# A change to a kernel

A Trainium2 kernel in raw Bass. Each change is traced through the code before it is run; then its result is given, and at the end why.

## The inputs

From the reference program:

~~~python
kernel_name = 'mk_adj_ffn_d1_adj_r2_494dba'
_drawn_inputs = setup_inputs
def setup_inputs(seed: int=0):
    np.random.seed(seed)
    _w = jnp.asarray
    def _rec_inputs():
        import jax
        import jax.numpy as jnp
        _gk = jax.random.key(seed)
        x = -0.0002928 + 1 * jax.random.normal(jax.random.fold_in(_gk, 1), (32, 256, 256), jnp.float32)
        _a = jax.random.bernoulli(jax.random.fold_in(_gk, 2), 0.0625, (32, 256, 256))
        adj = _a.astype(jnp.int32)
        return (x, adj)
    x, adj = _rec_inputs()
    def _L0_gnn_setup():
        import jax, jax.numpy as jnp
        import numpy as np
        NEG_SLOPE = 0.2
        key = jax.random.key(seed)
        k1, k2, k3, k4, k5 = jax.random.split(key, 5)
        B, N, H = (8, 512, 256)
        node_features = jax.random.normal(k1, (B, N, H), dtype=jnp.float32)
        adjacency_matrix = jax.random.randint(k2, (B, N, N), 0, 2, dtype=jnp.int32)
        scale = 1.0 / np.sqrt(2 * H)
        attn_w_src = jax.random.uniform(k3, (H,), jnp.float32, -scale, scale)
        attn_w_dst = jax.random.uniform(k4, (H,), jnp.float32, -scale, scale)
        attn_b = jax.random.uniform(k5, (1,), jnp.float32, -scale, scale)
        return {'node_features': node_features, 'adjacency_matrix': adjacency_matrix, 'attn_w_src': attn_w_src, 'attn_w_dst': attn_w_dst, 'attn_b': attn_b}
    _L0_gnn_all = _L0_gnn_setup()
    _L0_gnn_in = {k: v for k, v in _L0_gnn_all.items() if k in ('attn_w_src', 'attn_w_dst', 'attn_b')}
    del _L0_gnn_all
    def _L0_ffn_setup():
        import jax, jax.numpy as jnp
        import numpy as np
        H = 256
        FF = 4 * H
        E = 8
        K = 2
        B, S = (4, 2048)
        key = jax.random.key(seed)
        ks = jax.random.split(key, 4)
        s = 0.02
        return {'x': jax.random.normal(ks[0], (B, S, H), dtype=jnp.float32), 'Wg': jax.random.normal(ks[1], (H, E), dtype=jnp.float32) * s, 'bg': jnp.zeros((E,), dtype=jnp.float32), 'W1': jax.random.normal(ks[2], (E, H, FF), dtype=jnp.float32) * s, 'b1': jnp.zeros((E, FF), dtype=jnp.float32), 'W2': jax.random.normal(ks[3], (E, FF, H), dtype=jnp.float32) * s, 'b2': jnp.zeros((E, H), dtype=jnp.float32)}
    _L0_ffn_all = _L0_ffn_setup()
    _L0_ffn_in = {k: v for k, v in _L0_ffn_all.items() if k in ('Wg', 'bg', 'W1', 'b1', 'W2', 'b2')}
    del _L0_ffn_all
    return {'x': x, 'adj': adj, 'L0_gnn_attn_w_src': _L0_gnn_in['attn_w_src'], 'L0_gnn_attn_w_dst': _L0_gnn_in['attn_w_dst'], 'L0_gnn_attn_b': _L0_gnn_in['attn_b'], 'L0_ffn_Wg': _L0_ffn_in['Wg'], 'L0_ffn_bg': _L0_ffn_in['bg'], 'L0_ffn_W1': _L0_ffn_in['W1'], 'L0_ffn_b1': _L0_ffn_in['b1'], 'L0_ffn_W2': _L0_ffn_in['W2'], 'L0_ffn_b2': _L0_ffn_in['b2']}
def setup_inputs(seed=0):
    import zlib
    import numpy as np
    out = dict(_drawn_inputs(seed))
    spreads = {'L0_ffn_bg': (0.0, 0.1), 'L0_ffn_b1': (0.0, 0.35), 'L0_ffn_b2': (0.0, 0.1)}
    factors = {}
    for name, (base, spread) in spreads.items():
        noise = np.random.default_rng([zlib.crc32(name.encode()), seed]).standard_normal(out[name].shape)
        drawn = base * np.exp(spread * noise) if base else spread * noise
        out[name] = jnp.asarray(drawn.astype(out[name].dtype))
    for name, factor in factors.items():
        out[name] = (out[name] * factor).astype(out[name].dtype)
    return out
~~~

## The kernel

This version passes the check below. Parts that the changes do not touch are left out, as marked.

~~~python
from contextlib import ExitStack
import concourse.bass as bass
from concourse import mybir
F32 = mybir.dt.float32
F16 = mybir.dt.float16
BF16 = mybir.dt.bfloat16
I32 = mybir.dt.int32
ALU = mybir.AluOpType
ACT = mybir.ActivationFunctionType
AX = mybir.AxisListType
P = 128
GRAPHS = 32
N = 256
H = 256
E = 8
FF = 1024
RB = N // P
KT = H // P
FT = FF // P
# ... lines 20 to 23 left out
TILES = (2 * TOKENS) // TILE + E - 1
REGION = TOKENS + TILE
NULL_BASE = E * REGION
WORDS = H + 4
EPS = 1e-5
# ... lines 29 to 41 stand in the diff
        self.i = unit * m + o
    def back(self, n):
        return At(self.unit, self.m, self.o - n)
    def slot(self, n):
        return self.o % n
    def turn(self, n):
        return (self.unit // n) * self.m + self.o // n
    def within(self, n):
        return not isinstance(self.i, int) or 0 <= self.i < n
    def past(self, n):
        return not isinstance(self.i, int) or self.i >= n
def capped(value, n):
    return min(value, n) if isinstance(value, int) else value
def build_gat_moe(nc, x, adj, w_src, w_dst, attn_b, w_gate, b_gate, w1, b1, w2, b2, out):
# ... lines 56 to 62 left out
    with ctx:
        def sb(name, shape, dt):
            return ctx.enter_context(nc.sbuf_tensor(name, shape, dt))[tuple(slice(0, n) for n in shape)]
        def sem(name):
            return ctx.enter_context(nc.semaphore(name))
        ctx.enter_context(nc.allow_non_contiguous_dma(reason="a few small vectors"))
        ctx.enter_context(nc.allow_low_precision(reason="places are whole numbers below 2^24"))
        W = sb("W", [P, E * 4 * HALF], F16)
        arena_at = [4 * 4 * HALF]
        def arena(words, dt=F32):
            a = arena_at[0]
            arena_at[0] += 2 * words
            assert arena_at[0] <= E * 4 * HALF
            v = W[:, a:a + 2 * words]
            return v if dt == F16 else v.bitcast(dt)
        xb = [arena(RB * H).rearrange("p (r h) -> p r h", r=RB) for _ in range(8)]
        adjb = [arena(RB * N, I32).rearrange("p (r n) -> p r n", r=RB) for _ in range(4)]
        nf = [arena(RB * (H + 2)).rearrange("p (r h) -> p r h", r=RB) for _ in range(4)]
        nfT = [arena(KT * N).rearrange("p (k n) -> p k n", k=KT) for _ in range(2)]
        noedge = [arena(RB * N // 2, BF16).rearrange("p (r n) -> p r n", r=RB) for _ in range(2)]
        diag = [arena(RB * P).rearrange("p (j n) -> p j n", j=RB) for _ in range(2)]
# ... lines 84 to 90 stand in the diff
        row_region = sb("row_region", [P, 2 * COLS * WORDS], F32)
        rowbuf = row_region[:, :].rearrange("p (c w) -> p c w", w=WORDS)
        x2 += [sb(f"x2_{i}", [P, RB, H], F32) for i in range(2)]
# ... lines 94 to 102 left out
        yout = [sb(f"yout{i}", [P, SUB, H], F32) for i in range(2)]
        place_tok = [sb(f"place_tok{i}", [P, SUB], I32) for i in range(2)]
        place_w = [sb(f"place_w{i}", [P, SUB], F32) for i in range(2)]
# ... lines 106 to 111 stand in the diff
        minus_eye = sb("minus_eye", [P, RB, N], F32)
        rank = sb("rank", [P, COLS, E], F32)
        expert_no = sb("expert_no", [P, E + 1], F32)
        tile_no = sb("tile_no", [P, TILES], F32)
# ... lines 116 to 121 left out
        b1_rows = sb("b1_rows", [E * FT, P], F32)
        b1T = sb("b1T", [P, E * FT], F32)
# ... lines 124 to 136 stand in the diff
        rm = sb("rm", [P, RB], F32)
        ebias = [sb(f"ebias{i}", [P, 2, RB], F32) for i in range(2)]
# ... lines 139 to 144 left out
        top1 = sb("top1", [P, COLS], F32)
        top2 = sb("top2", [P, COLS], F32)
        rank1 = sb("rank1", [P, COLS], F32)
# ... lines 148 to 150 left out
        gate_w1 = sb("gate_w1", [P, COLS], F32)
# ... lines 152 to 161 left out
        past = e1_both[:, 0:TILES * (E + 1)].rearrange("p (t e) -> p t e", e=E + 1)
        tile_e = sb("tile_e", [P, TILES], F32)
        tile_rank = sb("tile_rank", [P, TILES], F32)
        tile_b = sb("tile_b", [P, TILES], F32)
# ... lines 166 to 168 left out
        bank = [ctx.enter_context(nc.psum_tensor(f"bank{i}", [P, 512], F32)) for i in range(4)]
        o_ps = ctx.enter_context(nc.psum_tensor("o_ps", [P, RB, 512], F32))
# ... lines 171 to 184 stand in the diff
        h_ps = [b[:, :].rearrange("p (f n) -> p f n", f=2) for b in h_ps]
        y_ps = [o_ps[:, i, :].rearrange("p (s h) -> p s h", s=SUB) for i in range(2)]
# ... lines 187 to 192 left out
        vconst_done = sem("vconst_done")
        trash_zeroed = sem("trash_zeroed")
        b1_turned = sem("b1_turned")
# ... lines 196 to 202 stand in the diff
        ad_ready = sem("ad_ready")
        ad_copied = sem("ad_copied")
        diag_ready = sem("diag_ready")
        mask_ready = sem("mask_ready")
# ... lines 207 to 215 stand in the diff
        xn_ready = sem("xn_ready")
# ... lines 217 to 219 left out
        logits_copied = sem("logits_copied")
# ... lines 221 to 224 left out
        place_steps = sem("place_steps")
# ... lines 226 to 242 left out
        added = sem("added")
# ... lines 244 to 257 stand in the diff
                tick(At(U, k // U, k % U))
# ... lines 259 to 273 left out
        def _(sp):
# ... lines 275 to 281 left out
            def load_adj(g):
                if g.within(GRAPHS):
                    if g.past(4):
                        sp.wait_ge(mask_ready, g.i - 3)
                    settle(sp, "sp")
                    sp.dma_start(adjb[g.slot(4)], adj_rows[bass.ds(g.i, 1)].rearrange("g p r n -> (g p) r n"))\
                        .then_inc(adj_in[g.slot(4)], 16)
            def store_x2(g):
                if g.within(GRAPHS):
                    sp.wait_ge(x2_steps, 3 * (g.i + 1))
                    settle(sp, "sp")
                    sp.dma_start(out_rows[bass.ds(g.i, 1)].rearrange("g p r h -> (g p) r h"), x2[g.slot(4)])\
                        .then_inc(x2_stored[g.slot(4)], 16)
            def load_w(q):
                if q >= 2:
                    sp.wait_ge(w_lo, q - 1)
                src = w1_rows if q % 2 == 0 else w2_rows
                sp.dma_start(stage[q % 2][:, :].rearrange("p (k f) -> p k f", k=KT if q % 2 == 0 else FT),
                             src[q // 2]).then_inc(w_in[q % 2], 16)
# ... lines 301 to 310 left out
            sp.dma_start(b1_rows[:, :], b1.rearrange("e (t p) -> (e t) p", p=P)).then_inc(vectors_in, 16)
# ... lines 312 to 323 stand in the diff
                    sp.wait_ge(vconst_done, 1)
                    sp.dma_start(out[TOKENS:TOKENS + TRASH, :], template[:, 0, 0:H]).then_inc(trash_zeroed, 16)
                if isinstance(k.i, int) and k.i == GRAPHS + 2:
                    sp.wait_ge(const_steps, CONSTS)
# ... lines 328 to 332 left out
            sp.wait_ge(plan_steps, PLAN)
# ... lines 334 to 358 left out
        def _(pool):
            done = [0]
            def const(ins):
                done[0] += 1
                ins.then_inc(const_steps, 1)
                pool.wait_ge(const_steps, done[0])
            const(nc.gpsimd.memset(ident[:, :], 0.0))
# ... lines 366 to 371 stand in the diff
            for i in range(4):
                const(nc.gpsimd.memset(nf[i][:, :, H:H + 1], 1.0))
# ... lines 374 to 391 left out
            pool.wait_ge(vconst_done, 1)
            const(nc.gpsimd.iota(template[:, 0, H:H + 1].bitcast(I32), pattern=[[0, 1]], base=TOKENS,
                                 channel_multiplier=1))
# ... lines 395 to 420 stand in the diff
                    pool.wait_ge(place_steps, PLACE * (g.turn(BATCH) + 1))
                    settle(pool, "pool")
                    for r in range(RB):
                        c = RB * g.slot(8) + r
                        for places in (slot_1, slot_2):
                            nc.gpsimd.indirect_dma_start(rows, bass.IndirectOffsetOnAxis(ap=places[:, c:c + 1], axis=0),
                                                         rowbuf[:, c, :], None).then_inc(scatter_done[g.slot(8)], 16)
            def free(g):
                if g.within(GRAPHS):
# ... lines 430 to 439 stand in the diff
                pool.wait_ge(s, 16 * GRAPHS // 4)
            pool.wait_ge(trash_zeroed, 16)
            def step(t):
# ... lines 443 to 453 left out
                if t.within(TILES):
                    pool.wait_ge(xr_in[t.slot(2)], 16 * (t.turn(2) + 1))
# ... lines 456 to 460 left out
        def _(sc):
            nc_act = nc.scalar.activation
            def exps(g):
# ... lines 464 to 495 stand in the diff
                    if g.past(2):
                        sc.wait_ge(logits_ready, g.i - 1)
                    nc_act(xnT[g.slot(2)], xnT_ps, ACT.Copy).then_inc(xnT_copied, 1)
            def gate(b):
                sc.wait_ge(choose_steps, CHOOSE * (b + 1))
                nc_act(gate_e[:, :], gate_e[:, :], ACT.Exp).then_inc(gate_exp, 1)
            def split_hi(q):
                sc.wait_ge(w_in[q % 2], 16 * (q // 2 + 1))
                if q // 2 >= 4:
                    sc.wait_ge(plan_steps, PLAN)
                    for s in x2_stored:
                        sc.wait_ge(s, 16 * GRAPHS // 4)
# ... lines 508 to 520 stand in the diff
            sc.wait_ge(passed["act"], 1)
            ticks(sc, tick)
            for q in range(4):
                split_hi(q)
            def x_hi(t):
                if t.within(TILES):
                    sc.wait_ge(xT_ready, t.i + 1)
                    if t.past(2):
                        sc.wait_ge(hidden_ready, 4 * (t.i - 1))
                    nc_act(xTh[t.slot(2)][:, :, :], xT_ps, ACT.Copy).then_inc(xT_hi, 1)
            def silu(t):
                if t.within(TILES):
                    e = sc.value_load(tile_expert[0:1, bass.ds(t.i, 1)], min_val=0, max_val=E - 1)
                    for j in range(4):
# ... lines 535 to 538 left out
                        for f in range(2):
                            ins = nc_act(act[j % 2][:, f, :], h_ps[j][:, f, :], ACT.Silu,
                                         bias=b1T[:, bass.ds(e * FT + 2 * j + f, 1)], scale=1.0 / WSCALE)
                        ins.then_inc(silu_ready, 1)
            def weigh(t):
                if t.within(TILES):
# ... lines 545 to 548 left out
                    for s in range(SUB):
                        nc_act(yout[t.slot(2)][:, s, :], ysum[t.slot(2)][:, s, :], ACT.Copy,
                               scale=place_w[t.slot(2)][:, s:s + 1]).then_inc(yout_ready, 1)
            sc.wait_ge(b1_ready, 1)
            sc.wait_ge(plan_steps, PLAN)
            nc_act(gate_e[:, 0:1], ones[:, 0:1], ACT.Silu).then_inc(passed["act"], 1)
# ... lines 555 to 562 left out
            steps(sc, step)
        @block.vector
# ... lines 565 to 577 stand in the diff
            def stats1(g):
                if g.within(GRAPHS):
                    dve.wait_ge(x_in[g.slot(8)], 16 * (g.turn(8) + 1))
                    if g.past(1):
                        dve.wait_ge(stats1_steps, 4 * g.i)
                    for r in range(RB):
# ... lines 584 to 593 stand in the diff
                    if g.past(1):
                        dve.wait_ge(stats2_steps, 4 * g.i)
# ... lines 596 to 634 stand in the diff
                    if g.past(2):
                        dve.wait_ge(scores_ready, g.i - 1)
                    v.tensor_tensor(noedge[g.slot(2)], adjb[g.slot(4)], minus_eye[:, :, :], ALU.is_equal)\
                        .then_inc(mask_ready, 1)
# ... lines 639 to 649 stand in the diff
                n = [0]
                def link(ins):
                    n[0] += 1
                    ins.then_inc(rowmax_steps, 1)
                    dve.wait_ge(rowmax_steps, 5 * g.i + n[0])
                a = ad[g.slot(2)][:, :, 0]
                dve.wait_ge(ad_copied, g.i + 1)
                dve.wait_ge(scores_ready, g.i + 1)
# ... lines 658 to 661 left out
                if g.past(2):
                    dve.wait_ge(exp_ready, 4 * (g.i - 1))
                link(v.tensor_tensor(ebias[g.slot(2)][:, 0, :], a, rm[:, :], ALU.subtract))
                link(v.scalar_tensor_tensor(out=ebias[g.slot(2)][:, 1, :], in0=a, scalar=SLOPE, in1=rm[:, :],
# ... lines 666 to 676 stand in the diff
                    if g.past(1):
                        dve.wait_ge(x2_steps, 3 * g.i)
                    v.reciprocal(rinv[:, :], o_ps[:, :, H]).then_inc(x2_steps, 1)
                    dve.wait_ge(x2_steps, 3 * g.i + 1)
                    if g.past(4):
                        dve.wait_ge(x2_stored[g.slot(4)], 16 * g.turn(4))
                    if g.past(4):
                        dve.wait_ge(xn_ready, 2 * (g.i - 3))
                    for r in range(RB):
                        v.scalar_tensor_tensor(out=x2[g.slot(4)][:, r, :], in0=o_ps[:, r, 0:H], scalar=rinv[:, r:r + 1],
                                               in1=xb[g.slot(8)][:, r, :], op0=ALU.mult, op1=ALU.add)\
                            .then_inc(x2_steps, 1)
            def copy_logits(g):
                if g.within(GRAPHS):
                    dve.wait_ge(logits_ready, g.i + 1)
                    c = RB * g.slot(BATCH)
                    v.tensor_tensor(lg[:, c:c + RB, :], lg_ps, bg_sb[:, :, :], ALU.add).then_inc(logits_copied, 1)
            def over_experts(a):
                return a.unsqueeze(2).to_broadcast((P, COLS, E))
            def choose(b):
                n = [0]
                def link(ins):
                    n[0] += 1
                    ins.then_inc(choose_steps, 1)
                    dve.wait_ge(choose_steps, CHOOSE * b + n[0])
# ... lines 702 to 713 left out
                link(v.tensor_tensor(hit[:, :, :], hit[:, :, :], rank[:, :, :], ALU.mult))
                link(v.tensor_reduce(rank2[:, :], hit[:, :, :], AX.X, ALU.max))
# ... lines 716 to 722 stand in the diff
                def link(ins):
                    n[0] += 1
                    ins.then_inc(place_steps, 1)
                    dve.wait_ge(place_steps, PLACE * b + n[0])
# ... lines 727 to 738 left out
                link(v.reciprocal(gate_w1[:, :], gate_w1[:, :]))
                link(v.tensor_tensor(rowbuf[:, mine, H + 1], gate_e[:, :], gate_w1[:, :], ALU.mult))
# ... lines 741 to 765 stand in the diff
                n[0] += 1
                ins.then_inc(plan_steps, 1)
                dve.wait_ge(plan_steps, n[0])
# ... lines 769 to 787 left out
            link(v.tensor_tensor(past[:, :, :], past[:, :, :], over_tiles(coef[:, :], E + 1), ALU.mult))
            link(v.tensor_reduce(tile_b[:, :], past[:, :, :], AX.X, ALU.add))
# ... lines 790 to 796 stand in the diff
                a = w_at(q // 2, 2 * (q % 2))
                v.scalar_tensor_tensor(out=W[:, a + HALF:a + 2 * HALF], in0=stage[q % 2][:, :], scalar=WSCALE,
                                       in1=W[:, a:a + HALF], op0=ALU.mult, op1=ALU.subtract).then_inc(w_lo, 1)
# ... lines 800 to 852 left out
        def _(pe):
# ... lines 854 to 857 left out
            def turn_nf(g):
                if g.within(GRAPHS):
# ... lines 860 to 862 left out
                    for r in range(RB):
                        for k in range(KT):
                            ins = tp(nfT_ps[:, k, r * P:(r + 1) * P], nf[g.slot(4)][:, r, k * P:(k + 1) * P],
                                     ident[:, :])
                    ins.then_inc(nfT_ready, 1)
            def attend(g):
                if g.within(GRAPHS):
                    pe.wait_ge(probsT_ready, g.i + 1)
                    if g.past(1):
                        pe.wait_ge(x2_steps, 3 * g.i)
                    for r in range(RB):
                        for j in range(RB):
                            ins = mm(o_ps[:, r, 0:H + 1], probsT[g.slot(2)][:, j, r * P:(r + 1) * P],
                                     nf[g.slot(4)][:, j, 0:H + 1], start=(j == 0), stop=(j == RB - 1))
                    ins.then_inc(attn_ready, 1)
            def node_scores(g):
                if g.within(GRAPHS):
# ... lines 880 to 889 stand in the diff
                                     start=(k == 0), stop=(k == KT - 1))
# ... lines 891 to 897 stand in the diff
                    for j in range(RB):
# ... lines 899 to 917 stand in the diff
                    if g.past(1):
                        pe.wait_ge(xnT_copied, g.i)
                    for r in range(RB):
                        for k in range(KT):
                            ins = tp(xnT_ps[:, k, r * P:(r + 1) * P],
                                     rowbuf[:, RB * g.slot(8) + r, k * P:(k + 1) * P], ident[:, :])
                    ins.then_inc(xnT_ready, 1)
# ... lines 925 to 939 stand in the diff
                    mm(pre_ps[:, c + 1:COLS, :], ones_bf[:, :],
                       sel[:, c:c + 1, :].to_broadcast((P, COLS - 1 - c, E)), start=False, stop=(c == COLS - 2))
                for c in range(COLS):
# ... lines 943 to 957 stand in the diff
                if t.within(TILES):
                    pe.wait_ge(xr_in[t.slot(2)], 16 * (t.turn(2) + 1))
                    if t.past(1):
                        pe.wait_ge(xT_lo, t.i)
                    for s in range(SUB):
                        for k in range(KT):
                            ins = tp(xT_ps[:, k, s * P:(s + 1) * P], xr[t.slot(2)][:, s, k * P:(k + 1) * P],
                                     ident[:, :])
                    ins.then_inc(xT_ready, 1)
            def hidden(t):
                if t.within(TILES):
# ... lines 969 to 972 left out
                    for j in range(4):
# ... lines 974 to 976 left out
                        for f in (2 * j, 2 * j + 1):
                            n = 0
                            for k in range(KT):
                                for part, xT in ((0, xTh), (0, xTl), (1, xTh)):
                                    at = (part * HALF + k * FF + f * P)
                                    ins = mm(h_ps[j][:, f % 2, :], W[:, bass.ds(e * (4 * HALF) + at, P)],
# ... lines 983 to 1025 left out
~~~

## The check

Each version is built for the chip and then run in the instruction-level simulator with its race detector on. The run must end, and the outputs must be finite and agree with the reference within bounds. A version can fail by a data race, a semaphore race, a deadlock, NaN or inf, wrong values, a read of memory that it has not written, or a refusal by the build. The simulator fills memory that was never written with NaN and refuses most reads of bytes that still belong to an earlier tile.

## Change 1, to the kernel above

~~~diff
--- before.py
+++ after.py
@@ -29,13 +29,11 @@
 SLOPE = 0.2
 BIG = 1e30
 WSCALE = 256.0
-MAGIC = 1597463007.0
 U = 8
 BATCH = 4
 COLS = BATCH * RB
 HALF = KT * FF
-LN_STEPS = 13
-STAGES = 40
+STAGES = 45
 class At:
     def __init__(self, unit, m, o):
         self.unit, self.m, self.o = unit, m, o
@@ -84,7 +82,6 @@
         e1_both = arena(2 * RB * N)
         e1 = [e1_both[:, i * RB * N:(i + 1) * RB * N].rearrange("p (r n) -> p r n", r=RB) for i in range(2)]
         e2 = [arena(RB * N).rearrange("p (r n) -> p r n", r=RB) for _ in range(2)]
-        e1T = arena(RB * N).rearrange("p (j n) -> p j n", j=RB)
         probsT = [arena(RB * N).rearrange("p (j n) -> p j n", j=RB) for _ in range(2)]
         x2 = [arena(RB * H).rearrange("p (r h) -> p r h", r=RB) for _ in range(2)]
         xnT = [arena(KT * N).rearrange("p (k n) -> p k n", k=KT) for _ in range(2)]
@@ -106,6 +103,8 @@
         place_q = sb("place_q", [P, SUB], F32)
         ident = sb("ident", [P, P], F32)
         ones = sb("ones", [P, P], F32)
+        eps = sb("eps", [P, RB], F32)
+        minus_half = sb("minus_half", [P, RB], F32)
         ones_bf = sb("ones_bf", [P, P], BF16)
         minus_big = sb("minus_big", [P, P], BF16)
         before = sb("before", [P, P], BF16)
@@ -124,13 +123,14 @@
         b2_sb = sb("b2_sb", [P, E, H], F32)
         stat1 = sb("stat1", [P, RB, 6], F32)
         stat2 = sb("stat2", [P, RB, 6], F32)
-        mv = [sb(f"mv{i}", [P, 2 * RB, 2], F32) for i in range(2)]
-        rstd = [sb(f"rstd{i}", [P, 2 * RB], F32) for i in range(2)]
+        mv1 = [sb(f"mv1_{i}", [P, RB, 2], F32) for i in range(2)]
+        mv2 = [sb(f"mv2_{i}", [P, RB, 2], F32) for i in range(2)]
+        var1 = sb("var1", [P, RB], F32)
+        var2 = sb("var2", [P, RB], F32)
+        rstd1 = [sb(f"rstd1_{i}", [P, RB], F32) for i in range(2)]
+        rstd2 = [sb(f"rstd2_{i}", [P, RB], F32) for i in range(2)]
+        shift1 = [sb(f"shift1_{i}", [P, RB], F32) for i in range(2)]
         shift2 = [sb(f"shift2_{i}", [P, RB], F32) for i in range(2)]
-        nv = sb("nv", [P, 2 * RB], F32)
-        nhalf = sb("nhalf", [P, 2 * RB], F32)
-        ny = sb("ny", [P, 2 * RB], F32)
-        nt = sb("nt", [P, 2 * RB], F32)
         ad = [sb(f"ad{i}", [P, RB, 2], F32) for i in range(2)]
         rmax = sb("rmax", [P, RB], F32)
         rz = sb("rz", [P, RB], F32)
@@ -171,14 +171,13 @@
         bank += [None, None] + [ctx.enter_context(nc.psum_tensor(f"bank{i}", [P, 512], F32)) for i in (6, 7)]
         nfT_ps = bank[0][:, :].rearrange("p (k n) -> p k n", k=KT)
         s_ps = bank[1][:, :].rearrange("p (r n) -> p r n", r=RB)
-        e1T_ps = bank[2][:, :].rearrange("p (j n) -> p j n", j=RB)
-        e2T_ps = bank[3][:, :].rearrange("p (j n) -> p j n", j=RB)
+        probsT_ps = bank[2][:, :].rearrange("p (j n) -> p j n", j=RB)
         xnT_ps = bank[6][:, :].rearrange("p (k n) -> p k n", k=KT)
         small = bank[7]
         ad_ps = small[:, 0:RB * 2].rearrange("p (r a) -> p r a", r=RB)
-        lg_ps = small[:, 16:16 + RB * E].rearrange("p (r e) -> p r e", r=RB)
-        pre_ps = small[:, 64:64 + COLS * E].rearrange("p (c e) -> p c e", c=COLS)
-        tot_ps = small[:, 128:128 + E]
+        lg_ps = bank[3][:, 0:RB * E].rearrange("p (r e) -> p r e", r=RB)
+        pre_ps = bank[3][:, 64:64 + COLS * E].rearrange("p (c e) -> p c e", c=COLS)
+        tot_ps = bank[3][:, 128:128 + E]
         b1T_ps = small[:, 256:256 + E * FT]
         xT_ps = bank[0][:, :].rearrange("p (k n) -> p k n", k=KT)
         h_ps = [bank[1], bank[2], bank[3], bank[6]]
@@ -196,7 +195,10 @@
         b1_ready = sem("b1_ready")
         stats1_steps = sem("stats1_steps")
         stats2_steps = sem("stats2_steps")
-        root_steps = sem("root_steps")
+        root1_steps = sem("root1_steps")
+        root2_steps = sem("root2_steps")
+        shift1_ready = sem("shift1_ready")
+        shift2_ready = sem("shift2_ready")
         nf_ready = sem("nf_ready")
         nfT_ready = sem("nfT_ready")
         nfT_copied = sem("nfT_copied")
@@ -207,9 +209,8 @@
         scores_ready = sem("scores_ready")
         rowmax_steps = sem("rowmax_steps")
         exp_ready = sem("exp_ready")
-        e1T_ready = sem("e1T_ready")
-        e2T_ready = sem("e2T_ready")
-        e1T_copied = sem("e1T_copied")
+        probs_ready = sem("probs_ready")
+        probs_turned = sem("probs_turned")
         probsT_ready = sem("probsT_ready")
         attn_ready = sem("attn_ready")
         x2_steps = sem("x2_steps")
@@ -244,14 +245,14 @@
         passed = {k: sem(f"passed_{k}") for k in ("pe", "act", "dve", "pool", "sp")}
         def settle(eng, who):
             eng.sem_inc(passed[who], 1)
-        CONSTS = 21
-        CHOOSE = 14
-        PLACE = 13
-        PLAN = 19
+        CONSTS = 23
+        CHOOSE = 13
+        PLACE = 12
+        PLAN = 18
         def ticks(eng, tick):
-            for k in range(U):
-                tick(At(U, 0, k))
-            with eng.Fori(1, GRAPHS // U) as m:
+            for k in range(2 * U):
+                tick(At(U, k // U, k % U))
+            with eng.Fori(2, GRAPHS // U) as m:
                 for k in range(U):
                     tick(At(U, m, k))
             for k in range(GRAPHS, STAGES):
@@ -312,12 +313,11 @@
             sp.dma_start(b2_sb[:, :, :].rearrange("p e h -> p (e h)"),
                          b2.rearrange("(a e) h -> a (e h)", a=1).to_broadcast((P, E * H))).then_inc(vectors_in, 16)
             def tick(k):
-                store_x2(k.back(8))
+                store_x2(k.back(9))
+                if not (isinstance(k.i, int) and k.i == 1):
+                    load_adj(k.back(1))
                 if not (isinstance(k.i, int) and k.i == 0):
                     load_x(k)
-                g = k.back(3)
-                if not (isinstance(g.i, int) and g.i == 0):
-                    load_adj(g)
                 if isinstance(k.i, int) and k.i == U - 1:
                     load_w(0)
                     load_w(1)
@@ -366,6 +366,8 @@
             const(nc.gpsimd.affine_select(out=ident[:, :], in_=ident[:, :], compare_op=ALU.not_equal, fill=1.0,
                                           base=0, pattern=[[-1, P]], channel_multiplier=1))
             const(nc.gpsimd.memset(ones[:, :], 1.0))
+            const(nc.gpsimd.memset(eps[:, :], EPS))
+            const(nc.gpsimd.memset(minus_half[:, :], -0.5))
             const(nc.gpsimd.memset(minus_eye[:, :, :], 0.0))
             const(nc.gpsimd.affine_select(out=minus_eye[:, :, :], in_=minus_eye[:, :, :], compare_op=ALU.not_equal,
                                           fill=-1.0, base=0, pattern=[[P, RB], [-1, N]], channel_multiplier=1))
@@ -395,26 +397,34 @@
             const(nc.gpsimd.iota(template[:, 1, H:H + 1].bitcast(I32), pattern=[[0, 1]], base=TOKENS,
                                  channel_multiplier=1))
             assert done[0] == CONSTS, done
-            def normalise(g):
-                if g.within(GRAPHS):
-                    pool.wait_ge(root_steps, LN_STEPS * (g.i + 1))
-                    if g.past(4):
-                        pool.wait_ge(attn_ready, g.i - 3)
+            def root1(g):
+                if g.within(GRAPHS):
+                    pool.wait_ge(stats1_steps, 4 * (g.i + 1))
+                    if g.past(1):
+                        pool.wait_ge(root1_steps, 2 * g.i)
                     settle(pool, "pool")
-                    p = g.slot(2)
-                    for r in range(RB):
-                        nc.gpsimd.tensor_scalar(nf[g.slot(4)][:, r, 0:H], xb[g.slot(8)][:, r, :],
-                                                mv[p][:, r, 0:1], rstd[p][:, r:r + 1],
-                                                ALU.subtract, ALU.mult).then_inc(nf_ready, 1)
-            def spread(g):
-                if g.within(GRAPHS):
-                    pool.wait_ge(ad_copied, g.i + 1)
-                    if g.past(2):
-                        pool.wait_ge(scores_ready, g.i - 1)
+                    nc.gpsimd.tensor_tensor(var1[:, :], mv1[g.slot(2)][:, :, 1], eps[:, :], ALU.add)\
+                        .then_inc(root1_steps, 1)
+                    pool.wait_ge(root1_steps, 2 * g.i + 1)
+                    if g.past(2):
+                        pool.wait_ge(nf_ready, 2 * (g.i - 1))
                     settle(pool, "pool")
-                    for j in range(RB):
-                        nc.gpsimd.tensor_scalar(diag[g.slot(2)][:, j, :], ident[:, :], ad[g.slot(2)][:, j, 1:2], None,
-                                                ALU.mult).then_inc(diag_ready, 1)
+                    nc.gpsimd.tensor_tensor(rstd1[g.slot(2)][:, :], var1[:, :], minus_half[:, :], ALU.pow)\
+                        .then_inc(root1_steps, 1)
+            def root2(g):
+                if g.within(GRAPHS):
+                    pool.wait_ge(stats2_steps, 4 * (g.i + 1))
+                    if g.past(1):
+                        pool.wait_ge(root2_steps, 2 * g.i)
+                    settle(pool, "pool")
+                    nc.gpsimd.tensor_tensor(var2[:, :], mv2[g.slot(2)][:, :, 1], eps[:, :], ALU.add)\
+                        .then_inc(root2_steps, 1)
+                    pool.wait_ge(root2_steps, 2 * g.i + 1)
+                    if g.past(2):
+                        pool.wait_ge(xn_ready, 2 * (g.i - 1))
+                    settle(pool, "pool")
+                    nc.gpsimd.tensor_tensor(rstd2[g.slot(2)][:, :], var2[:, :], minus_half[:, :], ALU.pow)\
+                        .then_inc(root2_steps, 1)
             def scatter(g):
                 if g.within(GRAPHS):
                     pool.wait_ge(xn_ready, 2 * (g.i + 1))
@@ -430,10 +440,10 @@
                     pool.wait_ge(scatter_done[g.slot(8)], 64 * (g.turn(8) + 1))
                     pool.sem_inc(rows_free, 1)
             def tick(k):
-                normalise(k)
-                spread(k.back(1))
-                scatter(k.back(8))
-                free(k.back(8))
+                scatter(k.back(13))
+                root1(k)
+                root2(k.back(5))
+                free(k.back(13))
             pool.sem_inc(rows_free, 8)
             ticks(pool, tick)
             for i, s in enumerate(x2_stored):
@@ -464,32 +474,41 @@
                 if g.within(GRAPHS):
                     sc.wait_ge(rowmax_steps, 5 * (g.i + 1))
                     if g.past(2):
-                        sc.wait_ge(e2T_ready, g.i - 1)
+                        sc.wait_ge(probs_turned, g.i - 1)
                     for r in range(RB):
                         nc_act(e1[g.slot(2)][:, r, :], s_ps[:, r, :], ACT.Exp,
                                bias=ebias[g.slot(2)][:, 0, r:r + 1]).then_inc(exp_ready, 1)
                         nc_act(e2[g.slot(2)][:, r, :], s_ps[:, r, :], ACT.Exp,
                                bias=ebias[g.slot(2)][:, 1, r:r + 1], scale=SLOPE).then_inc(exp_ready, 1)
+            def normalise(g):
+                if g.within(GRAPHS):
+                    sc.wait_ge(shift1_ready, g.i + 1)
+                    if g.past(4):
+                        sc.wait_ge(attn_ready, g.i - 3)
+                    p = g.slot(2)
+                    for r in range(RB):
+                        nc_act(nf[g.slot(4)][:, r, 0:H], xb[g.slot(8)][:, r, :], ACT.Identity,
+                               bias=shift1[p][:, r:r + 1], scale=rstd1[p][:, r:r + 1]).then_inc(nf_ready, 1)
             def copy_nfT(g):
                 if g.within(GRAPHS):
                     sc.wait_ge(nfT_ready, g.i + 1)
                     if g.past(2):
                         sc.wait_ge(ad_ready, g.i - 1)
                     nc_act(nfT[g.slot(2)], nfT_ps, ACT.Copy).then_inc(nfT_copied, 1)
-            def copy_e1T(g):
-                if g.within(GRAPHS):
-                    sc.wait_ge(e1T_ready, g.i + 1)
-                    if g.past(1):
-                        sc.wait_ge(probsT_ready, g.i)
-                    nc_act(e1T, e1T_ps, ACT.Copy).then_inc(e1T_copied, 1)
+            def copy_probsT(g):
+                if g.within(GRAPHS):
+                    sc.wait_ge(probs_turned, g.i + 1)
+                    if g.past(2):
+                        sc.wait_ge(attn_ready, g.i - 1)
+                    nc_act(probsT[g.slot(2)], probsT_ps, ACT.Copy).then_inc(probsT_ready, 1)
             def normalise2(g):
                 if g.within(GRAPHS):
-                    sc.wait_ge(root_steps, LN_STEPS * (g.i + 4))
+                    sc.wait_ge(shift2_ready, g.i + 1)
                     sc.wait_ge(rows_free, g.i + 1)
-                    p = (g.o + 3) % 2
+                    p = g.slot(2)
                     for r in range(RB):
                         nc_act(rowbuf[:, RB * g.slot(8) + r, 0:H], x2[g.slot(4)][:, r, :], ACT.Identity,
-                               bias=shift2[p][:, r:r + 1], scale=rstd[p][:, RB + r:RB + r + 1]).then_inc(xn_ready, 1)
+                               bias=shift2[p][:, r:r + 1], scale=rstd2[p][:, r:r + 1]).then_inc(xn_ready, 1)
             def copy_xnT(g):
                 if g.within(GRAPHS):
                     sc.wait_ge(xnT_ready, g.i + 1)
@@ -508,13 +527,14 @@
                 a = w_at(q // 2, 2 * (q % 2))
                 nc_act(W[:, a:a + HALF], stage[q % 2][:, :], ACT.Copy, scale=WSCALE).then_inc(w_hi, 1)
             def tick(k):
-                normalise2(k.back(4))
+                normalise2(k.back(6))
+                normalise(k.back(1))
+                exps(k.back(3))
+                copy_probsT(k.back(4))
                 copy_nfT(k.back(1))
-                exps(k.back(2))
-                copy_xnT(k.back(4))
-                copy_e1T(k.back(2))
-                b = k.back(8)
-                if k.o % BATCH == 0 and b.within(GRAPHS):
+                copy_xnT(k.back(6))
+                b = k.back(11)
+                if k.o % BATCH == 3 and b.within(GRAPHS):
                     gate(b.turn(BATCH))
             sc.wait_ge(const_steps, 3)
             nc_act(gate_e[:, 0:1], ones[:, 0:1], ACT.Exp).then_inc(passed["act"], 1)
@@ -565,13 +585,11 @@
         def _(dve):
             v = nc.vector
             v.memset(template[:, :, :], 0.0).then_inc(vconst_done, 1)
-            for i in range(2):
-                v.memset(mv[i][:, :, :], 1.0).then_inc(vconst_done, 1)
             v.memset(ad_bias[:, :, :], 0.0).then_inc(vconst_done, 1)
-            dve.wait_ge(vconst_done, 4)
+            dve.wait_ge(vconst_done, 2)
             dve.wait_ge(vectors_in, 16 * 8)
             v.tensor_copy(ad_bias[:, :, 0], attn_b_sb[:, 0:1].to_broadcast((P, RB))).then_inc(vconst_done, 1)
-            dve.wait_ge(vconst_done, 5)
+            dve.wait_ge(vconst_done, 3)
             dve.wait_ge(const_steps, CONSTS)
             dve.wait_ge(b1_turned, 1)
             v.tensor_copy(b1T[:, :], b1T_ps).then_inc(b1_ready, 1)
@@ -584,10 +602,10 @@
                         v.bn_stats(stat1[:, r, :], xb[g.slot(8)][:, r, :]).then_inc(stats1_steps, 1)
                     dve.wait_ge(stats1_steps, 4 * g.i + 2)
                     if g.past(2):
-                        dve.wait_ge(nf_ready, 2 * (g.i - 1))
+                        dve.wait_ge(shift1_ready, g.i - 1)
                     settle(dve, "dve")
                     for r in range(RB):
-                        v.bn_aggr(mv[g.slot(2)][:, r, :], stat1[:, r, :]).then_inc(stats1_steps, 1)
+                        v.bn_aggr(mv1[g.slot(2)][:, r, :], stat1[:, r, :]).then_inc(stats1_steps, 1)
             def stats2(g):
                 if g.within(GRAPHS):
                     dve.wait_ge(x2_steps, 3 * (g.i + 1))
@@ -596,39 +614,27 @@
                     for r in range(RB):
                         v.bn_stats(stat2[:, r, :], x2[g.slot(4)][:, r, :]).then_inc(stats2_steps, 1)
                     dve.wait_ge(stats2_steps, 4 * g.i + 2)
+                    if g.past(2):
+                        dve.wait_ge(shift2_ready, g.i - 1)
                     settle(dve, "dve")
                     for r in range(RB):
-                        v.bn_aggr(mv[(g.o + 3) % 2][:, RB + r, :], stat2[:, r, :]).then_inc(stats2_steps, 1)
-            def roots(k):
-                if not k.within(GRAPHS + 3):
-                    return
-                n = [0]
-                def link(ins):
-                    n[0] += 1
-                    ins.then_inc(root_steps, 1)
-                    dve.wait_ge(root_steps, LN_STEPS * k.i + n[0])
-                p = k.slot(2)
-                dve.wait_ge(stats1_steps, 4 * capped(k.i + 1, GRAPHS))
-                if k.past(3):
-                    dve.wait_ge(stats2_steps, 4 * (k.i - 2))
-                link(v.tensor_scalar(nv[:, :], mv[p][:, :, 1], EPS, None, ALU.add))
-                link(v.tensor_scalar(nhalf[:, :], nv[:, :], -0.5, None, ALU.mult))
-                link(v.tensor_scalar(ny[:, :].bitcast(I32), nv[:, :].bitcast(I32), -0.5, MAGIC, ALU.mult, ALU.add))
-                for i in range(3):
-                    link(v.tensor_tensor(nt[:, :], ny[:, :], ny[:, :], ALU.mult))
-                    link(v.tensor_tensor(nt[:, :], nt[:, :], nhalf[:, :], ALU.mult))
-                    if i < 2:
-                        link(v.scalar_tensor_tensor(out=ny[:, :], in0=nt[:, :], scalar=1.5, in1=ny[:, :],
-                                                    op0=ALU.add, op1=ALU.mult))
-                if k.past(2):
-                    dve.wait_ge(nf_ready, 2 * capped(k.i - 1, GRAPHS))
-                if k.past(5):
-                    dve.wait_ge(xn_ready, 2 * (k.i - 4))
-                link(v.scalar_tensor_tensor(out=rstd[p][:, :], in0=nt[:, :], scalar=1.5, in1=ny[:, :],
-                                            op0=ALU.add, op1=ALU.mult))
-                link(v.scalar_tensor_tensor(out=shift2[p][:, :], in0=mv[p][:, RB:2 * RB, 0], scalar=-1.0,
-                                            in1=rstd[p][:, RB:2 * RB], op0=ALU.mult, op1=ALU.mult))
-                assert n[0] == LN_STEPS, n
+                        v.bn_aggr(mv2[g.slot(2)][:, r, :], stat2[:, r, :]).then_inc(stats2_steps, 1)
+            def shifts1(g):
+                if g.within(GRAPHS):
+                    dve.wait_ge(root1_steps, 2 * (g.i + 1))
+                    if g.past(2):
+                        dve.wait_ge(nf_ready, 2 * (g.i - 1))
+                    p = g.slot(2)
+                    v.scalar_tensor_tensor(out=shift1[p][:, :], in0=mv1[p][:, :, 0], scalar=-1.0, in1=rstd1[p][:, :],
+                                           op0=ALU.mult, op1=ALU.mult).then_inc(shift1_ready, 1)
+            def shifts2(g):
+                if g.within(GRAPHS):
+                    dve.wait_ge(root2_steps, 2 * (g.i + 1))
+                    if g.past(2):
+                        dve.wait_ge(xn_ready, 2 * (g.i - 1))
+                    p = g.slot(2)
+                    v.scalar_tensor_tensor(out=shift2[p][:, :], in0=mv2[p][:, :, 0], scalar=-1.0, in1=rstd2[p][:, :],
+                                           op0=ALU.mult, op1=ALU.mult).then_inc(shift2_ready, 1)
             def mask(g):
                 if g.within(GRAPHS):
                     dve.wait_ge(adj_in[g.slot(4)], 16 * (g.turn(4) + 1))
@@ -639,11 +645,15 @@
             def copy_ad(g):
                 if g.within(GRAPHS):
                     dve.wait_ge(ad_ready, g.i + 1)
-                    if g.past(2):
-                        dve.wait_ge(rowmax_steps, 5 * (g.i - 1))
-                    if g.past(2):
-                        dve.wait_ge(diag_ready, 2 * (g.i - 1))
                     v.tensor_tensor(ad[g.slot(2)][:, :, :], ad_ps, ad_bias[:, :, :], ALU.add).then_inc(ad_copied, 1)
+            def spread(g):
+                if g.within(GRAPHS):
+                    dve.wait_ge(ad_copied, g.i + 1)
+                    if g.past(2):
+                        dve.wait_ge(scores_ready, g.i - 1)
+                    v.tensor_tensor(diag[g.slot(2)], ident[:, :].unsqueeze(1).to_broadcast((P, RB, P)),
+                                    ad[g.slot(2)][:, :, 1:2].to_broadcast((P, RB, P)), ALU.mult)\
+                        .then_inc(diag_ready, 1)
             def row_max(g):
                 if not g.within(GRAPHS):
                     return
@@ -666,11 +676,9 @@
                                             op0=ALU.mult, op1=ALU.subtract))
             def join(g):
                 if g.within(GRAPHS):
-                    dve.wait_ge(e2T_ready, g.i + 1)
-                    dve.wait_ge(e1T_copied, g.i + 1)
-                    if g.past(2):
-                        dve.wait_ge(attn_ready, g.i - 1)
-                    v.tensor_tensor(probsT[g.slot(2)], e2T_ps, e1T, ALU.max).then_inc(probsT_ready, 1)
+                    dve.wait_ge(exp_ready, 4 * (g.i + 1))
+                    p = g.slot(2)
+                    v.tensor_tensor(e1[p], e1[p], e2[p], ALU.max).then_inc(probs_ready, 1)
             def residual(g):
                 if g.within(GRAPHS):
                     dve.wait_ge(attn_ready, g.i + 1)
@@ -716,7 +724,6 @@
                 link(v.tensor_tensor(second[:, :, :], rank[:, :, :], over_experts(rank2[:, :]), ALU.is_equal))
                 link(v.tensor_tensor(sel[:, :, :], first[:, :, :], second[:, :, :], ALU.add))
                 link(v.tensor_tensor(gate_e[:, :], top2[:, :], top1[:, :], ALU.subtract))
-                link(v.tensor_scalar(gate_w1[:, :], rank1[:, :], 1.0, None, ALU.mult))
                 assert n[0] == CHOOSE, n
             def place(b, half):
                 n = [0]
@@ -741,25 +748,25 @@
                 link(v.tensor_tensor(rowbuf[:, mine, H + 2], gate_w1[:, :], rowbuf[:, mine, H + 1], ALU.subtract))
                 link(v.tensor_scalar(rowbuf[:, mine, H].bitcast(I32), rowbuf[:, mine, H].bitcast(I32),
                                      2 * BATCH * N, None, ALU.add))
-                link(v.tensor_copy(top1[:, :], top2[:, :]))
                 assert n[0] == PLACE, n
             def tick(k):
-                b = k.back(9)
-                if k.o % BATCH == 1 and b.within(GRAPHS):
-                    half = (b.o // BATCH) % 2
-                    place(b.turn(BATCH), half)
-                row_max(k.back(2))
+                shifts2(k.back(6))
+                shifts1(k.back(1))
+                row_max(k.back(3))
+                copy_ad(k.back(2))
+                spread(k.back(2))
+                copy_logits(k.back(7))
+                b = k.back(12)
+                if k.o % BATCH == 0 and b.within(GRAPHS):
+                    place(b.turn(BATCH), (b.o // BATCH) % 2)
+                residual(k.back(5))
+                stats2(k.back(5))
                 stats1(k)
-                copy_logits(k.back(5))
-                copy_ad(k.back(1))
-                residual(k.back(3))
-                stats2(k.back(3))
-                roots(k)
-                mask(k)
-                b = k.back(8)
-                if k.o % BATCH == 0 and b.within(GRAPHS):
+                mask(k.back(1))
+                join(k.back(3))
+                b = k.back(10)
+                if k.o % BATCH == 2 and b.within(GRAPHS):
                     choose(b.turn(BATCH))
-                join(k.back(2))
             ticks(dve, tick)
             n = [0]
             def link(ins):
@@ -790,7 +797,6 @@
             link(v.scalar_tensor_tensor(out=tile_b[:, :], in0=tile_no[:, :], scalar=float(TILE), in1=tile_b[:, :],
                                         op0=ALU.mult, op1=ALU.add))
             link(v.tensor_scalar(tile_base[:, :], tile_b[:, :], float(NULL_BASE), None, ALU.min))
-            link(v.tensor_copy(tile_b[:, 0:1], tile_no[:, 0:1]))
             assert n[0] == PLAN, n
             def split_lo(q):
                 dve.wait_ge(w_hi, q + 1)
@@ -880,10 +886,6 @@
                     pe.wait_ge(nfT_copied, g.i + 1)
                     if g.past(1):
                         pe.wait_ge(ad_copied, g.i)
-                    if g.past(4):
-                        pe.wait_ge(logits_copied, g.i - 3)
-                    if g.o % BATCH == 0 and g.past(8):
-                        pe.wait_ge(place_steps, PLACE * capped(g.back(8).turn(BATCH) + 1, GRAPHS // BATCH))
                     for r in range(RB):
                         for k in range(KT):
                             ins = mm(ad_ps[:, r, :], nfT[g.slot(2)][:, k, r * P:(r + 1) * P], w_sd[:, k, :],
@@ -891,7 +893,7 @@
                     ins.then_inc(ad_ready, 1)
             def edge_scores(g):
                 if g.within(GRAPHS):
-                    pe.wait_ge(diag_ready, 2 * (g.i + 1))
+                    pe.wait_ge(diag_ready, g.i + 1)
                     pe.wait_ge(mask_ready, g.i + 1)
                     if g.past(1):
                         pe.wait_ge(exp_ready, 4 * g.i)
@@ -899,19 +901,16 @@
                         mm(s_ps[:, :, j * P:(j + 1) * P], ones[:, :],
                            diag[g.slot(2)][:, j, :].unsqueeze(1).to_broadcast((P, RB, P)), start=(j == 0), stop=False)
                     mm(s_ps, minus_big[:, :], noedge[g.slot(2)], start=False, stop=True).then_inc(scores_ready, 1)
-            def turn_exps(g):
-                if g.within(GRAPHS):
-                    pe.wait_ge(exp_ready, 4 * (g.i + 1))
-                    if g.past(1):
-                        pe.wait_ge(e1T_copied, g.i)
+            def turn_probs(g):
+                if g.within(GRAPHS):
+                    pe.wait_ge(probs_ready, g.i + 1)
                     if g.past(1):
                         pe.wait_ge(probsT_ready, g.i)
-                    for src, dst, ready in ((e1, e1T_ps, e1T_ready), (e2, e2T_ps, e2T_ready)):
-                        for r in range(RB):
-                            for j in range(RB):
-                                ins = tp(dst[:, j, r * P:(r + 1) * P], src[g.slot(2)][:, r, j * P:(j + 1) * P],
-                                         ident[:, :])
-                        ins.then_inc(ready, 1)
+                    for r in range(RB):
+                        for j in range(RB):
+                            ins = tp(probsT_ps[:, j, r * P:(r + 1) * P], e1[g.slot(2)][:, r, j * P:(j + 1) * P],
+                                     ident[:, :])
+                    ins.then_inc(probs_turned, 1)
             def turn_xn(g):
                 if g.within(GRAPHS):
                     pe.wait_ge(xn_ready, 2 * (g.i + 1))
@@ -925,15 +924,17 @@
             def gate_logits(g):
                 if g.within(GRAPHS):
                     pe.wait_ge(xnT_copied, g.i + 1)
-                    pe.wait_ge(ad_copied, capped(g.i + 4, GRAPHS))
                     if g.past(1):
                         pe.wait_ge(logits_copied, g.i)
+                    if g.o % BATCH == 1 and g.past(4):
+                        pe.wait_ge(place_steps, PLACE * g.turn(BATCH))
                     for r in range(RB):
                         for k in range(KT):
                             ins = mm(lg_ps[:, r, :], xnT[g.slot(2)][:, k, r * P:(r + 1) * P], wg_sb[:, k, :],
                                      start=(k == 0), stop=(k == KT - 1))
                     ins.then_inc(logits_ready, 1)
             def count(b):
+                pe.wait_ge(logits_copied, capped(BATCH * b + BATCH + 1, GRAPHS))
                 pe.wait_ge(choose_steps, CHOOSE * b + 12)
                 mm(pre_ps, before[:, :], sel[:, :, :], start=True, stop=False)
                 for c in range(COLS - 1):
@@ -943,15 +944,15 @@
                     ins = mm(tot_ps, ones_bf[:, :], sel[:, c, :], start=(c == 0), stop=(c == COLS - 1))
                 ins.then_inc(prefix_ready, 1)
             def tick(k):
+                attend(k.back(5))
+                node_scores(k.back(2))
+                gate_logits(k.back(7))
+                turn_probs(k.back(4))
                 turn_nf(k.back(1))
-                attend(k.back(3))
-                node_scores(k.back(1))
-                turn_xn(k.back(4))
-                turn_exps(k.back(2))
-                edge_scores(k.back(1))
-                gate_logits(k.back(4))
-                b = k.back(8)
-                if k.o % BATCH == 0 and b.within(GRAPHS):
+                turn_xn(k.back(6))
+                edge_scores(k.back(2))
+                b = k.back(11)
+                if k.o % BATCH == 3 and b.within(GRAPHS):
                     count(b.turn(BATCH))
             ticks(pe, tick)
             def turn_x(t):
~~~

### Trace

1. The hunks, in order.
 - Constants: MAGIC and LN_STEPS go, STAGES becomes 45.
 - SBUF: `e1T` goes; `eps`, `minus_half`, `mv1/mv2`, `var1/var2`, `rstd1/rstd2`, `shift1` come.
 - PSUM: `probsT_ps` takes bank 2; `lg_ps`, `pre_ps`, `tot_ps` move from bank 7 to bank 3.
 - Semaphores: `root1_steps`, `root2_steps`, `shift1_ready`, `shift2_ready`, `probs_ready`, `probs_turned` replace the old ones. CONSTS 23, CHOOSE 13, PLACE 12, PLAN 18. `ticks` unrolls 16 trips and loops from m=2.
 - SP: store at back(9), adjacency at back(1).
 - Pool: two constants; `root1`, `root2` replace `normalise`, `spread`; scatter and free at back(13).
 - ACT: `normalise`, `copy_probsT`; new tick order and lags.
 - DVE: vconst counts; `shifts1/2`, `spread`, in-place `join`; one link less in choose, place and plan; new tick order.
 - PE: waits removed from `node_scores`; `turn_probs`; new waits in `gate_logits` and `count`; new order.

2. Counts. Two new `const` calls take 21 to 23. Each of choose, place and plan loses exactly one link: 14 to 13, 13 to 12, 19 to 18. `vconst_done` gets template, ad_bias, then the copy: waits 2 and 3 match. `edge_scores` now waits `diag_ready, g.i + 1` for one increment per graph. All agree.

3. SP. At k=1 `load_adj` is skipped for graph 0, as the old code skipped g=0; the preload is in left-out lines. `load_adj(4)` at k=5 waits mask_ready 1, given by mask(0) at DVE tick 1. `store_x2(0)` at k=9 waits x2_steps 3, given at DVE tick 5. No cycle there.

4. Normalisation chain. Is `mv1` rewritten too early? bn_aggr(2) waits shift1_ready 1, and `shifts1(0)` itself waited root1_steps 2, so both the variance and mean reads are over. `rstd1` slot 0 is rewritten by root1(2) after nf_ready 2, which comes after `shifts1(0)` through shift1_ready. `var1` is guarded by root1_steps 2g. The second layer norm has the same form with xn_ready. The Pool add and pow are linked by a semaphore wait, with SBUF operands only. The Trainium skill does not say whether Pool's tensor_tensor takes `pow`.

5. `copy_ad` lost its waits on rowmax and diag. Does copy_ad(2) overwrite `ad` slot 0 while it is read? row_max(0) runs at DVE tick 3 with a wait after each of its links; copy_ad(2) is at tick 4. The reader spread(0) is done once diag_ready is 1, on which edge_scores(0) waits; node_scores(2) on PE comes after that, and copy_ad(2) waits for it. Ordered.

6. Probabilities. `join` writes e1[p] after exp_ready 4(g+1). exps(2) waits probs_turned 1, which follows join(0) and the transpose of e1. turn_probs(1) waits probsT_ready 1, so bank 2 has been copied; copy_probsT(2) waits attn_ready 1. Ordered.

7. Bank 3 now holds logits, prefixes and totals. `count(0)` waits `capped(BATCH * b + BATCH + 1, GRAPHS)` = 5 on logits_copied, so the DVE reads of graphs 0 to 4 are over. PE runs count(0) at k=11 (o=3, back(11) gives 0), after gate_logits(4) in the same tick. DVE's copy_logits(4) is also at tick 11, and choose(0) was at tick 10. This one can be met.

8. The next access to bank 3 by PE is gate_logits(5), at k=12: m=1, o=4, back(7) gives o=-3 and i = 8-3 = 5. Its guard is `if g.o % BATCH == 1 and g.past(4)`: -3 % 4 = 1 and 5 >= 4, so it holds. `g.turn(BATCH)` = (8//4)*1 + (-3//4) = 2-1 = 1. The wait is place_steps >= 12.

9. Who raises place_steps to 12? Only `link` in `place`, one increment each, 12 in place(0). DVE calls `place` when `k.o % BATCH == 0` and k.back(12) is within range. At k=8 it is graph -4, outside; at k=12 it is o=-8, i=0, turn = 2-2 = 0. So place(0) is in DVE tick 12 and nowhere earlier.

10. Where in that tick? The order is shifts2, shifts1, row_max, copy_ad, spread, `copy_logits(k.back(7))`, then `place(...)`. copy_logits at tick 12 handles graph 5: `dve.wait_ge(logits_ready, g.i + 1)` means logits_ready >= 6. logits_ready gains one per gate_logits call; graphs 0 to 4 have given 5. The sixth comes from gate_logits(5) alone.

11. Could another path release either side? PE sits in gate_logits(5) before its matmuls, waiting for place(0); DVE sits in copy_logits(5), which its program places before place(0). Each engine's stream blocks at its own wait, and neither semaphore has another source. The operands are integers fixed in the unrolled ticks, so every schedule meets this cycle.

12. Can the run get as far as tick 12? ACT tick 12 includes normalise2(6), needing rows_free 7 against the initial 8. Pool's scatter(0) is at tick 13, and its roots up to tick 12 depend only on earlier DVE work. `gate(0)` at ACT tick 11 waits choose_steps 13, given at DVE tick 10. PE's attend(7) and node_scores(10) rest on earlier ticks or on DVE work before copy_logits. Nothing printed stops it sooner.

13. The remaining places. PE's b1T transposes in bank 7 are copied out at DVE's start, before `copy_ad` can run. Drain at k=44 gives scatter(31) and free(31), so STAGES 45 is enough. The plan and expert phases lose only dead copies.

14. Weighing: buffer reuse in steps 4 to 6 closes, and the only open point is Pool's `pow`. The certain fault is the cycle in tick 12: gate_logits(5) waits for place(0), place(0) stands after copy_logits(5), and copy_logits(5) waits for gate_logits(5). The forecast is a deadlock.

Verdict before the run: it deadlocks (chance of passing: 3 in 100).

### Result

The version deadlocked.

~~~text
DeadlockException: Deadlock detected!
simulate(): machine quiescent with 22 timeline(s) still parked — deadlock:
  Core 0: DVE waits for PE, PE waits for DVE.
  The program has branches, so an instruction said to be still to come may never run.
  Core 0: DVE is stuck at I-4236 (TensorTensor, kernel.py:701): logits_ready (Sem154) is 5 and must be >= 6. PE I-6774 (Matmult, kernel.py:933) would add 1, but comes 3 instructions after I-6771, where PE is stuck; 18 more instructions would add to it.
  Core 0: PE is stuck at I-6771 (Matmult, kernel.py:933): place_steps (Sem160) is 0 and must be >= 12. DVE I-4239 (TensorTensor, kernel.py:737) would add 1, but comes 2 instructions after I-4236, where DVE is stuck; 71 more instructions would add to it.
  Core 0: SP is stuck at I-164 (EventSemaphore, just before kernel.py:281): x2_steps (Sem150) is 21 and must be >= 24. DVE I-4265 (Reciprocal, kernel.py:687) would add 1, but comes 15 instructions after I-4236, where DVE is stuck; 50 more instructions would add to it.
  Core 0: ACT is stuck at
~~~

## Trying a fix

Steps 8 to 10 found this fault. DVE's `logits_ready` 5 against 6 is `copy_logits` of graph 5; PE's `place_steps` 0 against 12 is `gate_logits` of graph 5. SP's 21 against 24 follows from DVE's stop. ACT's entry is cut. `place` must precede that copy.

~~~diff
--- before.py
+++ after.py
@@ -756,8 +756,8 @@
                 copy_ad(k.back(2))
                 spread(k.back(2))
-                copy_logits(k.back(7))
                 b = k.back(12)
                 if k.o % BATCH == 0 and b.within(GRAPHS):
                     place(b.turn(BATCH), (b.o // BATCH) % 2)
+                copy_logits(k.back(7))
                 residual(k.back(5))
                 stats2(k.back(5))
~~~

`place(0)` now needs only `count(0)` and `gate(0)` of tick 11, so it can raise `place_steps` to 12 and release `gate_logits(5)`. The guard on bank 3 stays, every count is unchanged, and later batches keep the same order, up to batch 6 at tick 36. `choose` still follows the logits it needs. The risk is a race or wrong values after tick 12, or a wait in the left-out lines of `place`; the printed waits suggest neither. Chance of passing: 87 in 100.

The patched version passed the check.

The run confirms that the cycle is gone and that no second fault fails the check; the patched version was not run on a chip. The patch cures the fault and adds no order beyond what the guard asks: `gate_logits(5)` had to wait for `place(0)` anyway. The forecast's "needs only" is loose about DVE's stream, which also passes `copy_ad(10)`, fed by `node_scores(10)` in PE's tick 12. What it says `place` itself needs rests partly on left-out lines.

## Why change 1 failed

The deciding rule is in the code: each engine's printed stream blocks at its own wait, and the increments it owes stand behind that wait. Before the change `place` came first in DVE's tick. The PE guard then stood in `node_scores(8)`, at tick 9, where `place(0)` could run on `count(0)` of tick 8.

A chip would hang too: the Trainium skill's page "Debugging Trainium Hangs" lists unsatisfiable semaphore waits as a cause of hangs. That was not run.

The trace in hindsight. The forecast before the change was right, by the real cause. Steps 8 to 11 decided it.

Step 12 is false where it says Pool's "roots up to tick 12 depend only on earlier DVE work". `root1(12)` waits for `stats1_steps` 52, and `root2(7)` waits for `stats2_steps` 32. Both are given in DVE tick 12, after `copy_logits(5)`. The finding stands, since DVE reaches `copy_logits(5)` on `root1(11)` and `root2(6)` from Pool tick 11.

Step 13's "dead copies" rested partly on left-out lines. The doubt about `pow` in steps 4 and 14 is settled for build and simulator: the patched version keeps it and passes.

To carry over. When tick lags and call order change, evaluate each cross-engine wait at its first live tick and wherever a guard or a cap changes it. Check that the awaited increment does not stand, in the same tick or another, behind a wait that needs, directly or through other engines, something the waiting engine gives only after its own wait.
